# A change to a kernel

A Trainium2 kernel in raw Bass. Each change is traced through the code before it is run; then its result is given, and at the end why.

## The inputs

From the reference program:

~~~python
kernel_name = 'mk_vit_tower_cls_d2_tok_img1024_r4_02f7ba'
~~~

The reference program's inputs, by name, type and shape:

~~~text
x: float32 [64, 64, 64, 3]
cls_tok: float32 [1, 1, 256]
L0_tok_W: float32 [768, 256]
L0_attn_W_qkv: float32 [768, 256]
L0_attn_b_qkv: float32 [768]
L0_attn_W_out: float32 [256, 256]
L0_attn_b_out: float32 [256]
L0_ffn_in_proj_w: float32 [768, 256]
L0_ffn_in_proj_b: float32 [768]
L0_ffn_out_proj_w: float32 [256, 256]
L0_ffn_out_proj_b: float32 [256]
L0_ffn_gate_w: float32 [8, 256]
L0_ffn_gate_b: float32 [8]
L0_ffn_expert_w: float32 [8, 256, 256]
L0_ffn_expert_b: float32 [8, 256]
L0_ffn_ln1_w: float32 [256]
L0_ffn_ln1_b: float32 [256]
L0_ffn_ln2_w: float32 [256]
L0_ffn_ln2_b: float32 [256]
L1_attn_w_gate: float32 [256, 4]
L1_attn_w_q: float32 [256, 128]
L1_attn_w_k: float32 [4, 256, 128]
L1_attn_w_v: float32 [4, 256, 256]
L1_attn_w_gk1: float32 [4, 256, 16]
L1_attn_w_gk2: float32 [4, 16, 128]
L1_attn_b_gk: float32 [4, 128]
L1_attn_w_ks: float32 [256, 128]
L1_attn_w_vs: float32 [256, 256]
L1_attn_w_gk1s: float32 [256, 16]
L1_attn_w_gk2s: float32 [16, 128]
L1_attn_b_gks: float32 [128]
L1_attn_w_g: float32 [256, 256]
L1_attn_w_o: float32 [256, 256]
L1_attn_norm_w: float32 [64]
L1_ffn_Wr: float32 [256, 8]
L1_ffn_Wg: float32 [8, 256, 512]
L1_ffn_Wu: float32 [8, 256, 512]
L1_ffn_Wd: float32 [8, 512, 256]
L1_ffn_Sg: float32 [256, 512]
L1_ffn_Su: float32 [256, 512]
L1_ffn_Sd: float32 [512, 256]
~~~

## The kernel

This version passes the check below. Parts that the changes do not touch are left out, as marked.

~~~python
from contextlib import ExitStack
import concourse.bass as bass
from concourse import mybir
F32 = mybir.dt.float32
BF16 = mybir.dt.bfloat16
U32 = mybir.dt.uint32
ALU = mybir.AluOpType
ACT = mybir.ActivationFunctionType
AX = mybir.AxisListType
B, PATCHES, S = 64, 16, 17
E = 256
KC = E // 128
# ... lines 13 to 15 left out
TOK = SEQS * S
# ... lines 17 to 24 left out
PAIRM = MEM // 2
NE1, FF = 8, 512
EPS = 1e-5
# ... lines 28 to 78 left out
ARENA = {"tok": WIDTH["tok"], "patches": 2 * FC * TOK, "l0": WIDTH["l0"], "l0f": WIDTH["l0f"], "area0": AREA,
         "l1": WIDTH["l1"]}
EARLY = sum(w for k, w in ARENA.items() if k != "l1") // EW
FREED = 2
TAIL_TILES = 4
AHEAD = 4
WIDE = FF // 128 * TOK
def view(ap, off, *dims):
    return bass.AP(ap.tensor, ap.offset + off, [list(ap.ap[0])] + [list(d) for d in dims])
PLACES = {
    "pe": {
        "begin_first": (165.5, 414, 568.8, 641, 701.5),
        "front_first": (-440.7, -354.8, -310.1, -260.6, -258.5, -159, -132.9, -109, -77.5, -65.7, -61.1, -5, 20.8, 24.3, 51.7,
                        62.2, 117.2, 160.3, 204, 213.9, 231.6, 247.6, 270.2, 270.2, 309.9, 387.2),
        "back": (-258.9, -258.9, -258.9, -249.8, -233.7, -181.3, -128, -101.8, -30.8, -14.1, 15, 36, 36.6, 39, 41.4,
                 65, 108.8, 118.8, 124, 124, 142.4, 153.1, 196.7, 213.4, 239.1, 259.3),
        "begin": (339.6, 474.3, 523.5, 555.1, 747.1),
        "front": (-516.4, -308.9, -234.9, -226.4, -185, -159.9, -122.1, -20.5, 16.1, 27.5, 41.6, 79.5, 91.3, 161.1,
                  198.9, 220.4, 221.2, 234.4, 278.7, 279.9, 284.8, 311.2, 340.5, 375.7, 402.9, 440.3),
        "route": (298.7, 319.7, 392.8),
        "back_mid": (-271.6, -204, -181.9, -178.8, -176.2, -116.4, -73.1, -57.9, -47.5, 22.8, 67.4, 70.2, 70.2, 70.2, 75.1,
                     87.3, 113.9, 129.5, 150.7, 152.8, 164.9, 166.6, 215.3, 230.5, 246.8, 255.1),
        "front_last": (-584.8, -530.6, -220.5, -176.9, -138.1, -125.6, -68.2, -34.3, 56.3, 62.9, 100.5, 135.7, 135.7, 223.2,
                       234.7, 234.8, 237, 237, 242.9, 248.4, 261.7, 323, 350.3, 457.1, 516, 537.6),
        "route_mid": (286.5, 295.4, 409.9),
        "back_last": (-108.2, -108.2, -95, -88.8, -76.3, -71.9, -62, -59.3, -59.3, -49.3, -42.9, -39.5, -36.2, -33.1, -32.4,
                      -20.4, -6.3, -6.3, -6.2, -5.8, -5.2, -3.8, -1.2, 23.9, 52.5, 56),
        "route_last": (87, 117, 165.4),
# ... lines 107 to 142 stand in the diff
    "dve": {
        "begin_first": (603.9, 615, 795, 816.9),
        "front_first": (-531.3, -500.6, -461.8, -360.3, -217.4, -190.6, -150.3, -144.5, -144.5, -132.2, -102.6, -83, -27.5,
                        0.5, 22.1, 93.4, 236.5, 277.4, 320.1, 405.7, 456.4, 490.7, 638.5, 736.6, 787.2, 935.2),
        "back": (-452.2, -363.3, -300.6, -297.6, -249.6, -204, -176.9, -104.7, -6.2, 44.6, 126.7, 158, 193.8, 231.5,
                 313.7, 324.2),
        "begin": (551.7, 592.3, 707.7, 782),
        "front": (-487.4, -423.5, -387, -300, -250.7, -232.3, -196.9, -144.5, -92.8, 26.4, 56.1, 91.4, 119.4, 128.5,
                  183.9, 226.6, 274.7, 305, 425.2, 427, 438.6, 541.3, 577.4, 637.7, 679.4, 799.5),
        "route": (504.6, 527.9, 619),
        "back_mid": (-454.2, -439.3, -413.8, -339.5, -235.5, -130.4, -109.7, -97.9, -91.9, -52.8, -37.5, 31.5, 223.5,
                     334.9, 440.1, 497.4),
        "front_last": (-536.5, -485.1, -463.8, -422.2, -355.2, -289.1, -217.1, -127.5, -79.8, -44, 11.7, 20.2, 69.6, 71.3,
                       76.1, 100.6, 290.6, 320.1, 338.5, 534.1, 732.1, 750.8, 820.8, 858.3, 1063.2, 1141.2),
        "route_mid": (619.4, 653.6, 843.8),
        "back_last": (-124, -108.5, -106.4, -106.4, -79.6, -44.6, -39.7, -4.1, -2.6, 24, 25.7, 25.7, 38.7, 59.9, 113.4,
                      170.2),
        "route_last": (170.3, 170.3, 252.3),
        "shared": (-71.4, -58.6, -35, -20, 23, 25.8, 29.6, 87.4, 105.6, 131.5, 170.2, 357.2),
    },
}
class Steps:
    def __init__(self, eng, sem):
        self.eng, self.sem, self.n = eng, sem, 0
    def mark(self, ins):
        ins.then_inc(self.sem, 1)
        self.n += 1
    def wait(self):
        self.eng.wait_ge(self.sem, self.n)
    def end(self):
        self.wait()
        self.eng.sem_clear(self.sem)
# ... lines 175 to 184 left out
def in_turn(*parts):
    for p in parts:
        yield from p
def placed(places, half):
    for n, _ in enumerate(half):
        yield places[n]
def all_groups(eng, name, begin, front, back, route, shared, once=lambda: None):
    at = PLACES[name]
    b = lambda u, i, key="begin": placed(at[key], begin(u, i))
    f = lambda u, i, key="front": placed(at[key], front(u, i))
    k = lambda u, i, key="back": placed(at[key], back(u, i))
    r = lambda u, i, key="route": placed(at[key], route(u, i))
    weave(b(0, 0, "begin_first"))
    once()
    weave(f(0, 0, "front_first"), b(1, 0, "begin_first"))
# ... lines 200 to 202 left out
    weave(k(0, PAIRS - 1, "back_mid"), f(1, PAIRS - 1, "front_last"), r(0, PAIRS - 1, "route_mid"))
    weave(in_turn(k(1, PAIRS - 1, "back_last"), r(1, PAIRS - 1, "route_last")), placed(at["shared"], shared()))
def tower_kernel(nc, xp_d, packs_d, masks_d, experts_d, xs_d, out_d):
    with ExitStack() as ctx, ExitStack() as phase1:
        def keep(name, shape, dt=F32):
            return ctx.enter_context(nc.sbuf_tensor(name, shape, dt))
        def sb(name, shape, dt=F32):
            return phase1.enter_context(nc.sbuf_tensor(name, shape, dt))
        def sem(name):
            return ctx.enter_context(nc.semaphore(name))
        PS = [ctx.enter_context(nc.psum_tensor(f"ps{u}", [128, 4, 512], F32)) for u in (0, 1)]
        pack = {"route": keep("pack_route", [128, WIDTH["route"]])}
        h_all = keep("h_all", [128, GROUPS, E])
        held = keep("held", [128, NE1])
        xn_row = [keep(f"xn_row{u}", [128, E + MARKS]) for u in (0, 1)]
        row_u = [keep(f"row_u{u}", [128, 2], U32) for u in (0, 1)]
        xT_all = keep("xT_all", [128, KC * GROUPS * TOK])
        arena = keep("arena", [128, SLOTS * EW])
        used = 0
        for k, w in ARENA.items():
            pack[k] = arena[:, used:used + w]
            used += w
        area = sb("area", [128, AREA])
        pack["gk"] = area[:, 0:WIDTH["gk"]]
        xp = [pack["patches"][:, u * FC * TOK:(u + 1) * FC * TOK] for u in (0, 1)]
        C = {}
        for k, parts in PACKS.items():
            at = 0
            for name, w in parts:
                C[name] = pack[k][:, at:at + w]
                at += w
# ... lines 234 to 240 stand in the diff
        xn = [t[:, 0:E] for t in xn_row]
        xa = two("xa", [128, E])
        hb = two("hb", [128, E])
        xT = two("xT", [128, 4 * TOK])
        xTs = two("xT_by_step", [128, KC * 128])
        vS = two("v_padded", [128, H0 * 32])
        rdT = two("rdenT", [128, 2 * TOK])
        cT = two("cT", [128, TOK])
        qS, kS = two("q_shared", [128, TOK]), two("k_shared", [128, TOK])
        vsh = two("v_shared", [128, E])
        gs = two("silu_g", [128, E])
        ohT = two("combineT", [128, PAIRM * TOK])
        qM = two("q_mem", [128, MEM * SLOT])
        kM = two("k_mem", [128, MEM * SLOT])
        vM = two("v_mem", [128, PAIRM * E])
# ... lines 256 to 262 stand in the diff
        ssum, rsum = two("ssum", [128, 1]), two("rsum", [128, 1])
        mxh = two("mxh", [128, H0])
        nbq = [sb(f"minus_bq{k}", [128, KC]) for k in (0, 1)]
        c0, c1, cw = two("c0", [128, 8]), two("c1", [128, 8]), two("cw", [128, 8])
        mxp = two("mxp", [128, 8])
        p12, rp = two("p12", [128, 1]), two("rp", [128, 1])
        rt, w2, t9, s1, vd, code = (two(n, [128, 4]) for n in ("rt", "w2", "t9", "s1", "vd", "code"))
        ms, mse, rs4 = (two(n, [128, 4]) for n in ("ms", "mse", "rs4"))
        chose, both, place = two("chose", [128, 2 * NE1]), two("both", [128, NE1]), two("place", [128, NE1])
        pc, psum, rps = two("pc", [128, 2]), two("psum", [128, 1]), two("rps", [128, 1])
        row_f = two("row_f", [128, 2])
        U = [pack["area0"], area]
        SC = H0 * TOK
        dA = [U[u][:, 0:SC] for u in (0, 1)]
        kPT = [U[u][:, SC:2 * SC] for u in (0, 1)]
        qT = [U[u][:, 2 * SC:2 * SC + 2 * TOK] for u in (0, 1)]
        pT = [U[u][:, SC:2 * SC] for u in (0, 1)]
        rr = [U[u][:, SC:SC + E] for u in (0, 1)]
        rq = [U[u][:, SC + E:SC + 2 * E] for u in (0, 1)]
        acc = [U[u][:, 0:E] for u in (0, 1)]
        xg = [U[u][:, 0:512] for u in (0, 1)]
        OH = [U[u][:, 1024:1280] for u in (0, 1)]
        OHw = [U[u][:, 1280:1536] for u in (0, 1)]
        az = [U[u][:, 1536:1536 + DECAYS] for u in (0, 1)]
        qMh = [U[u][:, QM_AT:QS_AT] for u in (0, 1)]
        qSh = [U[u][:, QS_AT:EG_AT] for u in (0, 1)]
        egs = [U[u][:, EG_AT:AREA] for u in (0, 1)]
# ... lines 290 to 306 left out
        pool_ready = sem("pool_ready")
        own_f = {e: sem(f"{e}_front_step") for e in ("dve", "act")}
        own_b = {e: sem(f"{e}_back_step") for e in ("dve", "act")}
        stats, rstd_ready, norm = (
            {"a": sem(f"{n}_begin"), "f": sem(f"{n}_front"), "b": sem(f"{n}_back")} for n in (
                "stats", "rstd_ready", "norm"))
# ... lines 313 to 334 left out
        def nth(i, k, per_half, u):
            return i * (2 * per_half) + (u * per_half + k + 1)
# ... lines 337 to 339 left out
        ROOTS = 4
# ... lines 341 to 344 left out
        def _(sp):
# ... lines 346 to 354 left out
            sp.wait_ge(pool_ready, 3)
# ... lines 356 to 367 left out
            sp.wait_ge(stats["a"], nth(PAIRS - 1, 0, 1, 1))
# ... lines 369 to 379 left out
        def _(pe):
            mm, tp = nc.tensor.matmul, nc.tensor.transpose
            pe.wait_ge(landed["start"], 32)
            def turn(u, tk, half, blocks, bank=3):
                for c, s in enumerate(blocks):
                    last = tp(PS[u][:, bank, c * TOK:c * TOK + tk], s, C["turner"][:tk, :tk])
                last.then_inc(turned[half], 1)
# ... lines 387 to 408 left out
            def begin(u, i):
# ... lines 410 to 428 left out
            def front(u, i):
                tk = tokens(u, i)
                for k in (0, 1):
# ... lines 432 to 471 left out
                    for c in range(KC):
                        yield
                        pe.wait_ge((pt_act, pt_dve)[c], nth(i, k, 2, u))
                        for half in (0, 1):
                            for q in range(4):
                                hd = 8 * c + 2 * q + half
                                last = mm(PS[u][32 * q:32 * q + 32, 1, c * TOK:c * TOK + tk], C["ones_by_half"][:tk, half * 32:(half + 1) * 32],
                                          pT[u][:tk, hd * TOK:hd * TOK + tk], start=(half == 0), stop=(half == 1))
                        if c == KC - 1:
                            last.then_inc(rden, 1)
                        for half in (0, 1):
                            for q in range(4):
                                hd = 8 * c + 2 * q + half
                                last = mm(PS[u][32 * q:32 * q + 32, 0, c * TOK:c * TOK + tk], vS[u][:tk, hd * 32:(hd + 1) * 32],
                                          pT[u][:tk, hd * TOK:hd * TOK + tk], start=(half == 0), stop=(half == 1))
# ... lines 487 to 513 left out
            def back(u, i):
# ... lines 515 to 699 left out
                                  arena[:, 2 * KC * FF + f * E:2 * KC * FF + (f + 1) * E], start=(f == 0), stop=(f == FF // 128 - 1))
                    last.then_inc(sh_downed, 1)
                yield
                gated(0)
                yield
                upped(0)
                for n in range(1, TAIL_TILES):
                    yield
                    gated(n)
                    yield
                    downed(n - 1)
                    yield
                    upped(n)
                yield
                downed(TAIL_TILES - 1)
            def once():
                pe.wait_ge(landed["small"], 32)
                for n in range(GATES * KC):
                    j, c = divmod(n, KC)
                    last = mm(PS[1][:, n // 4, n % 4 * 128:(n % 4 + 1) * 128], C["wgk1T"][:LOW, j * E + c * 128:j * E + (c + 1) * 128],
                              C["wgk2"][:LOW, j * 128:(j + 1) * 128], start=True, stop=True)
                last.then_inc(fused, 1)
            all_groups(pe, "pe", begin, front, back, route, shared, once)
        @block.scalar
        def _(act):
            A = nc.scalar.activation
            nc.scalar.preload_act_table_set("natural_log_exp_and_others")
            act.wait_ge(landed["l0"], 16)
# ... lines 728 to 739 stand in the diff
                for n in (0, 1):
                    last = A(qT[u][:, n * TOK:n * TOK + tk], PS[u][:, 0, n * TOK:n * TOK + tk],
# ... lines 742 to 747 stand in the diff
            def front(u, i):
                tk = tokens(u, i)
                own = Steps(act, own_f["act"])
                for k in (0, 1):
                    if k == 1:
                        yield
                        copy_turn(u, "f", nth(i, 0, TF, u)).then_inc(turn_copied["f"], 1)
                        yield
                        act.wait_ge(x_kept[u], i + 1)
                        copy_turn(u, "f", nth(i, 1, TF, u), bank=0, to=2).then_inc(turn_copied["f"], 1)
                        yield from copy_q(u, tk, i, 1)
                    for b in range(4):
                        yield
                        act.wait_ge(maxed, nth(i, 4 * k + b, 8, u))
                        for hd in range(4 * b, 4 * b + 4):
                            last = A(dA[u][:tk, hd * TOK:hd * TOK + tk], PS[u][:tk, hd // 4, (hd % 4) * TOK:(hd % 4) * TOK + tk],
                                     ACT.Exp, scale=-1.0, bias=mxh[u][:tk, hd:hd + 1])
                        last.then_inc(exped, 1)
                    yield
                    act.wait_ge(p_turned, nth(i, 2 * k, 4, u))
                    turned_heads = [512, 2], [TOK, 4], [1, tk]
                    A(view(pT[u][:tk], 0, [4 * TOK, 2], [TOK, 4], [1, tk]), view(PS[u][:tk, 0, :], 0, *turned_heads), ACT.Copy).then_inc(pt_act, 1)
                    yield
                    act.wait_ge(rden, nth(i, k, 2, u))
                    rd = view(rdT[u][:], 0, [TOK, KC], [1, tk])
# ... lines 773 to 778 stand in the diff
                softmax_exp(u, tk, "f", nth(i, 0, 1, u), NE0, pr)
# ... lines 780 to 785 stand in the diff
                seqs = tk // S
                own = Steps(act, own_b["act"])
                def sigmoid_parts(g, dst):
                    own.mark(A(dst, g, ACT.Abs))
                    own.wait()
                    own.mark(A(dst, dst, ACT.Exp, scale=-1.0))
                    own.wait()
                    A(dst, dst, ACT.Ln, bias=1.0).then_inc(sig_out, 1)
                    yield
                    act.wait_ge(sig_in, nth(i, 0, 1, u))
                    A(dst, dst, ACT.Exp).then_inc(sig_out, 1)
                yield
                copy_turn(u, "b", nth(i, 0, TB, u)).then_inc(turn_copied["b"], 1)
                A(view(xTs[u][:], 0, [128, KC], [SEQS, S], [1, seqs]), view(PS[u][:, 3, :], 0, [TOK, KC], [1, S], [S, seqs]),
                  ACT.Copy).then_inc(by_step, 1)
                yield
                softmax_exp(u, tk, "b", nth(i, 0, 2, u), MEM, pr)
                yield
                act.wait_ge(gate["b"], nth(i, 0, 2, u))
                A(gs[u][:tk, :], PS[u][:tk, 1, 0:E], ACT.Copy).then_inc(g_copied, 1)
                yield
                act.wait_ge(sh_prod, nth(i, 0, 1, u))
                A(qS[u][:], PS[u][:, 2, 0:TOK], ACT.Copy, scale=QSCALE1)
                A(kS[u][:], PS[u][:, 2, TOK:2 * TOK], ACT.Copy).then_inc(sh_copied, 1)
                yield
                act.wait_ge(vs_prod, nth(i, 0, 1, u))
                A(vsh[u][:TOK, :], PS[u][:TOK, 3, 0:E], ACT.Copy).then_inc(sh_copied, 1)
                yield
                act.wait_ge(g_copied, nth(i, 0, 1, u))
                yield from sigmoid_parts(gs[u][:tk, :], egs[u][:tk, :])
# ... lines 816 to 823 left out
                A(qM[u][:], PS[u][:, 1, 0:256], ACT.Copy, scale=QSCALE1)
# ... lines 825 to 829 left out
                own.mark(A(az[u], az[u], ACT.Exp, scale=-1.0))
                own.wait()
                A(az[u], az[u], ACT.Ln, bias=1.0).then_inc(lned, 1)
                yield
                act.wait_ge(vm_prod, nth(i, 0, 1, u))
                A(vM[u][:], PS[u][:, 2, :], ACT.Copy).then_inc(qm_copied, 1)
                def mem_exp(mp):
                    act.wait_ge(exponents, nth(i, mp, PAIRM, u))
                    for side in (0, 1):
                        m = 2 * mp + side
                        last = A(U[u][:, m * MCOLS:(m + 1) * MCOLS], PS[u][:, side, 0:MCOLS], ACT.Exp, scale=1.0 / GATE_NORM)
                    last.then_inc(dexped_m, 1)
                def sh_exp(b, bank):
                    lo, hi = S_BANKS[b]
                    act.wait_ge(sh_exponents, nth(i, b, SB, u))
                    A(U[u][:, lo:hi], PS[u][:, bank, 0:hi - lo], ACT.Exp, scale=1.0 / GATE_NORM).then_inc(dexped, 1)
                yield
                mem_exp(0)
                yield
                sh_exp(0, 2)
                yield
                sh_exp(1, 3)
                yield
                mem_exp(1)
                yield
                sh_exp(2, 2)
                yield
                act.wait_ge(om_prod, nth(i, 0, 1, u))
# ... lines 858 to 863 stand in the diff
                yield
                copy_turn(u, "b", nth(i, 2, TB, u), bank=1, to=2).then_inc(turn_copied["b"], 1)
                yield
                softmax_exp(u, tk, "b", nth(i, 1, 2, u), NE1, pr)
            def shared():
                for n in range(TAIL_TILES):
                    e, g = sh_e[n % 2], PS[0][:, 3 * (n % 2), 0:WIDE]
                    yield
                    act.wait_ge(sh_gated, n + 1)
                    A(e, g, ACT.Abs).then_inc(sh_act, 1)
                    act.wait_ge(sh_act, 2 * n + 1)
                    A(e, e, ACT.Exp, scale=-1.0).then_inc(sh_act, 1)
                    act.wait_ge(sh_act, 2 * n + 2)
                    A(e, e, ACT.Ln, bias=1.0).then_inc(sh_logged, 1)
                    yield
                    act.wait_ge(sh_low, n + 1)
                    A(e, e, ACT.Exp).then_inc(sh_sig, 1)
            def once():
                act.wait_ge(fused, 1)
                for b in range(2):
                    A(wgk[:, b * 512:(b + 1) * 512], PS[1][:, b, :], ACT.Copy)
                A(wgk[:, 1024:GATES * KC * 128], PS[1][:, 2, 0:GATES * KC * 128 - 1024], ACT.Copy).then_inc(fuse_copied, 1)
            all_groups(act, "act", begin, front, back, route, shared, once)
        @block.gpsimd
        def _(pool):
            G = nc.gpsimd
            for u in UU:
                G.memset(vS[u][:], 0.0)
                G.memset(lg4[u][:], FAR)
# ... lines 893 to 898 stand in the diff
            G.memset(held[:], -1.0).then_inc(pool_ready, 1)
            pool.wait_ge(landed["start"], 32)
            for n, t in enumerate((blank, *xn_row)):
                G.tensor_copy(t[:, E:], C["row_marks"][:, n * MARKS:(n + 1) * MARKS]).then_inc(pool_ready, 1)
            for u in UU:
                pool.sem_inc(xn_free[u], 1)
# ... lines 905 to 916 stand in the diff
                    yield
                    pool.wait_ge(landed["l0"], 16)
                    if k == 0:
                        pool.wait_ge(norm["a"], nth(i, 0, 1, u))
# ... lines 921 to 932 stand in the diff
                pool.wait_ge(onehot, nth(i, 0, 1, u))
                G.tensor_tensor(view(OHw[u][:tk], 0, [SLOT, MEM], [1, SLOT]), view(OH[u][:tk], 0, [SLOT, MEM], [1, SLOT]),
                                view(w2[u][:tk], 0, [1, MEM], [0, SLOT]), ALU.mult).then_inc(weighted, 1)
                yield
                pool.wait_ge(landed["late"], 32)
                pool.wait_ge(sh_copied, nth(i, 0, 2, u))
                G.tensor_tensor(view(qSh[u], 0, [H1, TOK], [1, H1]), view(qS[u][:], 0, [1, TOK], [0, H1]),
                                view(C["hsel"], 0, [0, TOK], [1, H1]), ALU.mult).then_inc(q_spread, 1)
                yield
                pool.wait_ge(qm_copied, nth(i, 0, 2, u))
                G.tensor_tensor(view(qMh[u], 0, [SLOTS_USED * H1, MEM], [H1, SLOTS_USED], [1, H1]), view(qM[u][:], 0, [SLOT, MEM], [1, SLOTS_USED], [0, H1]),
                                view(C["hsel"], 0, [0, MEM], [0, SLOTS_USED], [1, H1]), ALU.mult).then_inc(q_spread, 1)
                for p, steps in enumerate(S_PARTS):
                    at, wide = S_AT[p]
                    yield
                    pool.wait_ge(dexped, nth(i, max(p - 1, 0), SB, u))
                    e = view(U[u][:], at, [wide, len(steps)], [1, wide])
                    G.tensor_tensor(e, e, view(kS[u][:], 0, [0, len(steps)], [1, wide]), ALU.mult).then_inc(sh_pairs, 1)
                yield
                pool.wait_ge(landed["late"], 32)
                pool.wait_ge(gs_ready, nth(i, 0, 1, u))
                G.tensor_tensor(gs[u][:tk, :], gs[u][:tk, :], C["norm_w"][:tk, :], ALU.mult).then_inc(gs_scaled, 1)
# ... lines 955 to 962 stand in the diff
                pool.wait_ge(turn_copied["b"], nth(i, 2, TB, u))
                G.tensor_copy(view(xT_all[:], (2 * i + u) * TOK, [GROUPS * TOK, KC], [1, TOK]),
                              view(xT[u][:], 2 * TOK, [TOK, KC], [1, TOK])).then_inc(x_kept[u], 1)
                if (u, i) == (1, PAIRS - 1):
                    return
                pool.wait_ge(cleared, (NE1 + 1) * 16)
                pool.wait_ge(placed_rows[u], i + 2)
                for j in (0, 1):
                    G.indirect_dma_start(xs_d, bass.IndirectOffsetOnAxis(row_u[u][:tk, j:j + 1], 0),
                                         xn_row[u][:tk, :], None).then_inc(scattered[u], 16)
            all_groups(pool, "pool", begin, front, back, route, lambda: ())
        @block.vector
        def _(dve):
            V = nc.vector
            TT, TS, STT = V.tensor_tensor, V.tensor_scalar, V.scalar_tensor_tensor
            dve.wait_ge(pool_ready, 5)
            dve.wait_ge(landed["start"], 32)
            def statistics(own, u, tk, half, src):
# ... lines 981 to 993 stand in the diff
                return STT(dst[u][:tk, :], src[u][:tk, :], rstd[u][:tk, :], C[b][:tk, :], ALU.mult, ALU.add)
            def two_largest(own, u, tk, half, n, x):
                own.wait()
                own.mark(V.max(mx8[u][:tk, :], x[u][:tk, :]))
                own.wait()
                TS(d8[u][:tk, 0:n], x[u][:tk, 0:n], mx8[u][:tk, 0:1], None, ALU.subtract).then_inc(logits[half], 1)
                own.mark(V.max_index(ix[u][:tk, :], mx8[u][:tk, :], x[u][:tk, :]))
                own.wait()
                own.mark(V.tensor_copy(ixf[u][:tk, :], ix[u][:tk, 0:2]))
                own.wait()
            def inverse_sum(own, u, tk, half, value):
                dve.wait_ge(softmaxed[half], value)
                own.mark(V.reciprocal(rsum[u][:tk, :], ssum[u][:tk, :]))
            def split_keys(u, tk, i, k):
                yield
                dve.wait_ge(landed["l0"], 16)
                dve.wait_ge(qkv[k], nth(i, k, 3, u))
                for c in range(KC):
                    last = STT(view(kPT[u], 2 * c * TOK, [TOK, 2], [1, tk]), view(PS[u][:, 1, :], c * TOK, [0, 2], [1, tk]),
                               C[f"bqk{k}"][:, 2 + c:3 + c], view(C["headmask"], 0, [1, 2], [0, tk]), ALU.add, ALU.mult)
                last.then_inc(k_split[k], 1)
            def copy_v(u, tk, i, k):
                yield
                dve.wait_ge(qkv[k], nth(i, 2 - 2 * k, 3, u))
                pairs = [2 * D0, 8], [D0, 2], [1, D0]
                TT(view(vS[u][:tk], 0, [64, 8], [48, 2], [1, D0]), view(PS[u][:tk, 2, :], 0, *pairs),
                   view(C[f"bv{k}"][:tk], 0, *pairs), ALU.add).then_inc(v_copied[k], 1)
            def begin(u, i):
                own = Steps(dve, own_b["dve"])
                yield
                dve.wait_ge(tok_used[u], i + 1)
                own.mark(TT(h[u][:TOK, :], PS[u][:TOK, 2, 0:E], C["cls_rows"][:TOK, :], ALU.add))
                statistics(own, u, TOK, "a", h)
                yield
                dve.wait_ge(rstd_ready["a"], nth(i, 0, 1, u))
                normalize(u, TOK, "a", h, xa)
                own.end()
                yield from split_keys(u, TOK, i, 0)
                yield from copy_v(u, TOK, i, 0)
            def front(u, i):
                tk = tokens(u, i)
                own = Steps(dve, own_f["dve"])
                mark, wait = own.mark, own.wait
                for k in (0, 1):
                    if k == 1:
                        yield from copy_v(u, tk, i, 1)
                        yield from split_keys(u, tk, i, 1)
                    for b in range(4):
                        yield
                        dve.wait_ge(scores, nth(i, 4 * k + b, 8, u))
                        V.tensor_reduce(mxh[u][:tk, 4 * b:4 * b + 4], view(PS[u][:tk, b, :], 0, [TOK, 4], [1, tk]), AX.X, ALU.min).then_inc(maxed, 1)
                    yield
                    dve.wait_ge(p_turned, nth(i, 2 * k + 1, 4, u))
                    V.tensor_copy(view(pT[u][:tk], 8 * TOK, [4 * TOK, 2], [TOK, 4], [1, tk]),
# ... lines 1048 to 1059 left out
                    mark(TT(dst[u][:tk, :], PS[u][:tk, 1, 0:E], hb[u][:tk, :], ALU.add))
                    statistics(own, u, tk, "f", dst)
                    if k == 0:
                        yield
                        dve.wait_ge(rstd_ready["f"], nth(i, 0, ROOTS, u))
# ... lines 1065 to 1071 left out
                        TT(view(rr[u][:tk], 1, [2, 128]), view(rq[u][:tk], 1, [2, 128]), view(rr[u][:tk], 1, [2, 128]), ALU.add).then_inc(roped, 1)
                    else:
                        yield
                        dve.wait_ge(landed["late"], 32)
                        weighted_norm(own, u, tk, nth(i, 1, ROOTS, u), xn, xa, "ln1_w", "ln1_b").then_inc(norm["f"], 1)
                yield
                dve.wait_ge(gate["f"], nth(i, 0, 1, u))
                mark(TT(lg[u][:tk, :], PS[u][:tk, 0, 0:NE0], C["b_gate0"][:tk, :], ALU.add))
                two_largest(own, u, tk, "f", NE0, lg)
                mark(TS(c0[u][:tk, :], C["eight"][:tk, :], ixf[u][:tk, 0:1], None, ALU.is_equal))
                wait()
                mark(STT(c1[u][:tk, :], C["eight"][:tk, :], ixf[u][:tk, 1:2], c0[u][:tk, :], ALU.is_equal, ALU.add))
# ... lines 1084 to 1087 left out
                for j in range(4):
                    yield
                    for e in range(2):
# ... lines 1091 to 1098 left out
                        ins = STT(acc[u][:tk, :], PS[u][:tk, 1 + j % 3, e * E:(e + 1) * E], cw[u][:tk, 2 * j + e:2 * j + e + 1],
                                  (xa if (j, e) == (0, 0) else acc)[u][:tk, :], ALU.mult, ALU.add)
# ... lines 1101 to 1107 left out
                mark(TT(acc[u][:tk, :], acc[u][:tk, :], PS[u][:tk, 0, 256:512], ALU.add))
                statistics(own, u, tk, "f", acc)
                yield
                mark(weighted_norm(own, u, tk, nth(i, 2, ROOTS, u), acc, xa, "ln2_w", "ln2_b"))
                wait()
                mark(TT(h[u][:tk, :], h[u][:tk, :], xa[u][:tk, :], ALU.add))
                statistics(own, u, tk, "f", h)
                own.end()
            def back(u, i):
                tk = tokens(u, i)
                own = Steps(dve, own_b["dve"])
# ... lines 1119 to 1126 left out
                dve.wait_ge(rstd_ready["f"], nth(i, 3, ROOTS, u))
# ... lines 1128 to 1130 left out
                mark(V.tensor_copy(lg4[u][:tk, 0:MEM], PS[u][:tk, 1, E:E + MEM]))
                two_largest(own, u, tk, "b", MEM, lg4)
                mark(TS(t9[u][:tk, :], C["eight"][:tk, 0:MEM], ixf[u][:tk, 0:1], None, ALU.is_equal))
                wait()
                STT(rt[u][:tk, :], C["eight"][:tk, 0:MEM], ixf[u][:tk, 1:2], t9[u][:tk, :], ALU.is_equal, ALU.add).then_inc(routed, 1)
# ... lines 1136 to 1141 left out
                mark(V.tensor_reduce(p12[u][:tk, :], c0[u][:tk, 0:MEM], AX.X, ALU.add))
                wait()
                mark(V.reciprocal(rp[u][:tk, :], p12[u][:tk, :]))
                wait()
                mark(TS(w2[u][:tk, :], c0[u][:tk, 0:MEM], rp[u][:tk, :], None, ALU.mult))
# ... lines 1147 to 1149 left out
                mark(TS(t9[u][:tk, :], PS[u][:tk, 0, 12:16], -float(SLOTS_USED), 0.0, ALU.add, ALU.max))
# ... lines 1151 to 1155 left out
                mark(STT(code[u][:tk, :], s1[u][:tk, :], C["seq9"][:tk, :], vd[u][:tk, :], ALU.add, ALU.mult))
# ... lines 1157 to 1159 left out
                yield from sigmoid(gs[u][:tk, :], egs[u][:tk, :])
# ... lines 1161 to 1163 left out
                TT(lgz[u][:], PS[u][:, 3, 0:DECAYS], C["bgk"], ALU.add).then_inc(z_ready, 1)
# ... lines 1165 to 1197 left out
                mark(V.tensor_copy(oS[u][:tk, :], PS[u][:tk, 2, 0:E]))
# ... lines 1199 to 1201 left out
                mark(V.tensor_reduce(ms[u][:tk, :], view(sq[u][:tk], 0, [DV, H1], [1, DV]), AX.X, ALU.add))
                wait()
                TS(mse[u][:tk, :], ms[u][:tk, :], 1.0 / DV, EPS, ALU.mult, ALU.add).then_inc(rms_ms, 1)
# ... lines 1205 to 1213 left out
                TT(view(h_all[:tk], (2 * i + u) * E, [1, E]), h[u][:tk, :], PS[u][:tk, 1, 0:E], ALU.add)
                mark(TT(h[u][:tk, :], h[u][:tk, :], PS[u][:tk, 1, 0:E], ALU.add))
                statistics(own, u, tk, "b", h)
                yield
                dve.wait_ge(rstd_ready["b"], nth(i, 0, 1, u))
                normalize(u, tk, "b", h, xn)
                own.end()
            def route(u, i):
                tk = tokens(u, i)
                own = Steps(dve, own_r)
# ... lines 1224 to 1226 left out
                mark(V.tensor_copy(lg[u][:tk, :], PS[u][:tk, 0, 0:NE1]))
# ... lines 1228 to 1232 left out
                TT(both[u][:tk, :], chose[u][:tk, 0:NE1], chose[u][:tk, NE1:2 * NE1], ALU.add).then_inc(chosen, 1)
                V.tensor_copy(xn_row[u][:tk, FIRST:FIRST + 1], ixf[u][:tk, 0:1])
                yield
                inverse_sum(own, u, tk, "b", nth(i, 1, 2, u))
                mark(V.max(mxp[u][:tk, :], pr[u][:tk, :]))
                wait()
                mark(TS(pc[u][:tk, :], mxp[u][:tk, 0:2], rsum[u][:tk, :], None, ALU.mult))
# ... lines 1240 to 1242 left out
                TS(xn_row[u][:, ROW:ROW + 1], xn_row[u][:, ROW:ROW + 1], float(2 * TOK), None, ALU.add)
                mark(STT(psum[u][:tk, :], pc[u][:tk, 0:1], 1e-20, pc[u][:tk, 1:2], ALU.add, ALU.add))
                mark(TT(place[u][:tk, :], held[:tk, :], PS[u][:tk, 0, 16:16 + NE1], ALU.add))
                wait()
                mark(V.reciprocal(rps[u][:tk, :], psum[u][:tk, :]))
                mark(TT(held[:], held[:], PS[u][:, 0, 24:24 + NE1], ALU.add))
# ... lines 1249 to 1252 left out
                mark(V.tensor_reduce(row_f[u][:tk, :], chose2, AX.X, ALU.add))
                wait()
                mark(STT(row_f[u][:tk, :], ixf[u][:tk, :], float(REGION), row_f[u][:tk, :], ALU.mult, ALU.add))
                wait()
                V.tensor_copy(row_u[u][:tk, :], row_f[u][:tk, :]).then_inc(placed_rows[u], 1)
                own.end()
            def shared():
                for n in range(TAIL_TILES):
# ... lines 1261 to 1272 left out
                    TT(h_all[:TOK, n, :], h_all[:TOK, n, :], PS[0][:TOK, 2, 0:E], ALU.add).then_inc(sh_added, 1)
            all_groups(dve, "dve", begin, front, back, route, shared)
# ... lines 1275 to 1277 left out
def expert_phase(nc, ctx, PS, C, arena, w_landed, h_all, xT_all, held, xn_last, row_last, placed_last, shared_added, scattered, out_stored, experts_d, xs_d, out_d):
    def sb(name, shape, dt=F32):
        return ctx.enter_context(nc.sbuf_tensor(name, shape, dt))
    def sem(name):
        return ctx.enter_context(nc.semaphore(name))
    over, nt, tend, moved = sb("over", [128, NE1 * FULL]), *(sb(n, [128, NE1]) for n in ("nt", "tend", "moved"))
    tno, first = sb("tile_expert", [128, TILES]), sb("is_first", [128, TILES])
    weight, row_no = sb("row_weight", [128, TILES]), sb("row_no", [128, TILES], U32)
    past, tef, teu = sb("past", [128, TILES * NE1]), sb("tef", [128, TILES]), sb("teu", [128, TILES], mybir.dt.int32)
    steps_, trf, tru = sb("row_steps", [128, TILES * NE1]), sb("tile_row_f", [128, TILES]), sb("tile_row_u", [128, TILES], mybir.dt.int32)
    xs = [sb(f"xs{n}", [128, E + MARKS]) for n in range(AHEAD)]
    xsT, eg, hm, hmT, y = ([sb(f"{n}{u}", [128, w]) for u in (0, 1)]
# ... lines 1290 to 1414 left out
    def _(act):
        A = nc.scalar.activation
# ... lines 1417 to 1420 left out
        def log_part(t):
            e = inner_of(t, eg[t % 2][:])
            act.wait_ge(astep, 2 * t + 1)
            A(e, e, ACT.Exp, scale=-1.0).then_inc(astep, 1)
            act.wait_ge(astep, 2 * t + 2)
            A(e, e, ACT.Ln, bias=1.0).then_inc(logged, 1)
        def sigmoid(t):
            e = inner_of(t, eg[t % 2][:])
            act.wait_ge(lowered, t + 1)
            A(e, e, ACT.Exp).then_inc(sigmoided, 1)
# ... lines 1431 to 1433 left out
        def copy_y(t):
# ... lines 1435 to 1438 left out
            if routed(t):
                act.wait_ge(row_marked, j + 1)
                A(y[t % 2][:], PS[t % 2][:, 0, 256:512], ACT.Copy, scale=weight[:, j:j + 1]).then_inc(y_copied, 1)
# ... lines 1442 to 1459 left out
    def _(pool):
        G = nc.gpsimd
        pool.wait_ge(placed_last, PAIRS + 1)
        for j in (0, 1):
            G.indirect_dma_start(xs_d, bass.IndirectOffsetOnAxis(row_last[:LAST_TOK, j:j + 1], 0), xn_last[:LAST_TOK, :],
                                 None).then_inc(scattered[1], 16)
        pool.wait_ge(out_stored, GROUPS * 16)
        for t in range(ALL):
# ... lines 1468 to 1471 left out
            if is_shared(t):
                first, n = tokens_of(j)
                G.dma_start(out_d[first:first + n, :], y[t % 2][:n, :], accum_op=ALU.add).then_inc(y_stored[t % 2], 16)
            else:
                G.indirect_dma_start(out_d, bass.IndirectOffsetOnAxis(row_no[:, j:j + 1], 0), y[t % 2][:], None,
                                     bounds_check=B * S - 1, oob_is_err=False, compute_op=ALU.add).then_inc(y_stored[t % 2], 16)
    @block.vector
    def _(dve):
        V = nc.vector
        TT, TS, STT = V.tensor_tensor, V.tensor_scalar, V.scalar_tensor_tensor
# ... lines 1482 to 1490 left out
        link(V.tensor_reduce(nt[T, :], view(over[T], 0, [FULL, NE1], [1, FULL]), AX.X, ALU.add))
        link(V.tensor_tensor_scan(tend[T, :], C["step_e"][T, :], nt[T, :], 0.0, ALU.mult, ALU.add))
        link(TS(moved[T, :], nt[T, :], -128.0, float(REGION), ALU.mult, ALU.add))
        link(TT(view(past[T], 0, [NE1, TILES], [1, NE1]), view(C["tile_no"][T], 0, [1, TILES], [0, NE1]),
                view(tend[T], 0, [0, TILES], [1, NE1]), ALU.is_ge))
        link(V.tensor_reduce(tef[T, :], view(past[T], 0, [NE1, TILES], [1, NE1]), AX.X, ALU.add))
        link(TT(view(steps_[T], 0, [NE1, TILES], [1, NE1 - 1]), view(past[T], 0, [NE1, TILES], [1, NE1 - 1]),
                view(moved[T], 0, [0, TILES], [1, NE1 - 1]), ALU.mult))
        link(V.tensor_reduce(trf[T, :], view(steps_[T], 0, [NE1, TILES], [1, NE1 - 1]), AX.X, ALU.add))
        link(TT(trf[T, :], trf[T, :], C["tile_row"][T, :], ALU.add))
        link(TS(trf[T, :], trf[T, :], float(NE1 * REGION), None, ALU.min))
        link(V.tensor_copy(tru[T, :], trf[T, :]))
        link(TS(tno[T, :], tef[T, :], float(NE1 - 1), None, ALU.min))
        link(TS(tef[T, :], tno[T, :], 1.0, float(EW), ALU.add, ALU.mult))
        V.tensor_copy(teu[T, :], tef[T, :]).then_inc(tables, 1)
        def copy_rows(t):
# ... lines 1507 to 1509 left out
            V.tensor_copy(xsT[u][:], PS[u][:, 0, 0:256]).then_inc(r_copied, 1)
            at = slice(j, j + 1)
            V.tensor_copy(row_no[:, at], x[:, ROW:ROW + 1])
            link(STT(first[:, at], x[:, FIRST:FIRST + 1], tno[:, at], x[:, DW:DW + 1], ALU.is_equal, ALU.mult))
            TT(weight[:, at], first[:, at], x[:, W1:W1 + 1], ALU.add).then_inc(row_marked, 1)
# ... lines 1515 to 1536 left out
def _pack_arrays(inp, np):
# ... lines 1538 to 1559 left out
    half = np.arange(64) // 32
    a["ones_by_half"] = row((np.arange(64) % 32 // D0 == half).astype(f))
# ... lines 1562 to 1583 left out
    bias = np.zeros((128, PAIRM + 1, 128), f)
    bias[:, :PAIRM] = inp["L1_attn_b_gk"].reshape(PAIRM, 2, 1, 128).repeat(SLOT, 2).transpose(1, 2, 0, 3).reshape(128, PAIRM, 128)
    bias[SLOT - 1::SLOT, :PAIRM] = FAR
    bias[:TOK, PAIRM], bias[TOK, PAIRM] = inp["L1_attn_b_gks"], FAR
    a["bgk"] = bias.reshape(128, -1)
# ... lines 1589 to 1635 left out
def kernel(**inputs):
# ... lines 1637 to 1639 left out
    from concourse.bass_utils import run_bass_kernel_spmd as run
# ... lines 1641 to 1671 left out
~~~

## The check

Each version is built for the chip and then run in the instruction-level simulator with its race detector on. The run must end, and the outputs must be finite and agree with the reference within bounds. A version can fail by a data race, a semaphore race, a deadlock, NaN or inf, wrong values, a read of memory that it has not written, or a refusal by the build. The simulator fills memory that was never written with NaN and refuses most reads of bytes that still belong to an earlier tile.

## Change 1, to the kernel above

~~~diff
--- before.py
+++ after.py
@@ -107,36 +107,36 @@
         "shared": (-121.4, -121.4, -121.4, -54.4, -37.3, -8.1, 9.9, 43.2, 47.9, 54.9, 66.8, 166.7),
     },
     "act": {
-        "begin_first": (111.9, 191.1),
-        "front_first": (-465.8, -443.4, -443.4, -326.3, -287.8, -233.6, -221.3, -184.1, -120.8, -103.8, -90.6, -89.6, -78.6,
-                        -74.5, -74.5, -73.8, -72.9, 9.8),
+        "begin_first": (111.8, 111.9, 191.1),
+        "front_first": (-465.8, -443.4, -443.4, -326.3, -287.8, -233.6, -221.4, -221.3, -184.1, -120.8, -103.8, -90.6, -89.6,
+                        -78.6, -74.5, -74.5, -73.9, -73.8, -72.9, 9.8, 19.8, 69.8),
         "back": (-217.1, -210.2, -204.5, -166, -154.9, -154.9, -72.9, -1.5, 28.5, 29.4, 58.3, 58.3, 58.5, 60.5, 89.9,
-                 89.9, 102.8, 120.9, 131.6),
-        "begin": (224.3, 402.6),
-        "front": (-494.3, -214.1, -195.6, -191.8, -175.1, -98.9, 37, 66, 92.8, 105, 105, 111, 115.9, 124.8, 130.9, 137,
-                  160.3, 179.6),
+                 89.9, 102.8, 120.9, 131.6, 141.6),
+        "begin": (224.2, 224.3, 402.6),
+        "front": (-494.3, -214.1, -195.6, -191.8, -175.1, -98.9, 36.9, 37, 66, 92.8, 105, 105, 111, 115.9, 124.8, 130.9,
+                  136.9, 137, 160.3, 179.6, 189.6, 239.6),
         "route": (165.2, 171.6),
         "back_mid": (-377.8, -339.4, -296.4, -252.7, -243.7, -202.4, -193.8, -172.7, -148.9, -148.9, -133.4, -111.3,
-                     -104.8, -89.1, -89.1, -89.1, -89.1, -80.2, 23.1),
-        "front_last": (-494.7, -394, -306.4, -287.6, -258.8, -242, -145.8, -130.5, -87.8, -86.9, -80.4, -46.4, -20.9, -6.6,
-                       -3.6, 7.6, 85.7, 221.8),
+                     -104.8, -89.1, -89.1, -89.1, -89.1, -80.2, 23.1, 33.1),
+        "front_last": (-494.7, -394, -306.4, -287.6, -258.8, -242, -145.9, -145.8, -130.5, -87.8, -86.9, -80.4, -46.4, -20.9,
+                       -6.6, -3.6, 7.5, 7.6, 85.7, 221.8, 231.8, 281.8),
         "route_mid": (39.1, 93.9),
         "back_last": (-165.5, -127.9, -124.1, -105.3, -98, -90.9, -90.9, -77, -74.5, -33.3, -28.6, -13.7, -7.5, -7.5, -7.5,
-                      -7.5, 9.5, 10.3, 19.5),
+                      -7.5, 9.5, 10.3, 19.5, 22.5),
         "route_last": (79.1, 89),
         "shared": (-141.8, -72.2, -70.3, -20.1, 10.1, 16.7, 50.8, 73.5),
     },
     "pool": {
-        "begin_first": (33.5,),
-        "front_first": (-350.7, -256.4, -240.5, -22.7, 75.2, 390.9),
-        "back": (-513, -470.7, -288.3, -264.1, -240.7, -228.2, -207.5, -180.9, -152.8, 29.1),
-        "begin": (-92,),
-        "front": (-423.4, -365.6, -217, -8.4, 83, 197),
+        "begin_first": (),
+        "front_first": (-350.7, -240.5),
+        "back": (-513, -470.7, -288.3, -264.1, -240.7, -228.2, -207.5, -180.9, -152.8),
+        "begin": (),
+        "front": (-423.4, -217),
         "route": (69.9,),
-        "back_mid": (-432, -394.1, -380.7, -252.4, -237.4, -232.9, -227.9, -197.3, -108.2, -7.9),
-        "front_last": (-553.5, -419.8, -182.9, -62.1, 109.7, 204.9),
+        "back_mid": (-432, -394.1, -380.7, -252.4, -237.4, -232.9, -227.9, -197.3, -108.2),
+        "front_last": (-553.5, -182.9),
         "route_mid": (34.9,),
-        "back_last": (-88.9, 4.5, 4.5, 30.5, 48.7, 67.9, 69.6, 69.6, 75.5, 99.5),
+        "back_last": (-88.9, 4.5, 4.5, 30.5, 48.7, 67.9, 69.6, 69.6, 75.5),
         "route_last": (127.2,),
         "shared": (),
     },
@@ -234,7 +234,7 @@
         masks = sb("masks", [128, 3 * TOK], BF16)
         blank = sb("blank_row", [128, E + MARKS])
         wgk = sb("gate_weights", [128, GATES * KC * 128])
-        roots = sb("roots", [128, 4])
+        roots, eps = sb("roots", [128, 4]), sb("eps", [128, 1])
         def two(name, shape, dt=F32):
             return [sb(f"{name}{u}", shape, dt) for u in (0, 1)]
         h = two("h", [128, E])
@@ -256,7 +256,7 @@
         lgz = two("log_decay", [128, DECAYS])
         AbM = two("a_mem", [128, PAIRM * H1 * 128])
         AbS = two("a_shared", [128, H1 * TOK])
-        st, mv, ve, rstd = two("st", [128, 6]), two("mv", [128, 2]), two("ve", [128, 1]), two("rstd", [128, 1])
+        st, mv, lv, rstd = two("st", [128, 6]), two("mv", [128, 2]), two("log_var", [128, 1]), two("rstd", [128, 1])
         lg, lg4, d8, pr, mx8 = (two(n, [128, 8]) for n in ("lg", "lg4", "d8", "pr", "mx8"))
         ix = two("ix", [128, 8], U32)
         ixf = two("ixf", [128, 2])
@@ -728,12 +728,18 @@
             for k in (0, 1):
                 A(nbq[k][:], C[f"bqk{k}"][:, 0:KC], ACT.Copy, scale=-float(D0) ** -0.5).then_inc(bias_scaled, 1)
             act.wait_ge(bias_scaled, 2)
+            act.wait_ge(pool_ready, 3)
             def copy_turn(u, half, value, bank=3, to=0):
                 act.wait_ge(turned[half], value)
                 return A(xT[u][:, to * TOK:(to + 2) * TOK], PS[u][:, bank, 0:2 * TOK], ACT.Copy)
             def softmax_exp(u, tk, half, value, n, dst):
                 act.wait_ge(logits[half], value)
                 A(dst[u][:tk, 0:n], d8[u][:tk, 0:n], ACT.Exp, accum_out=ssum[u][:tk, :]).then_inc(softmaxed[half], 1)
+            def inverse_root(own, u, tk, half, value):
+                act.wait_ge(stats[half], value)
+                own.mark(A(lv[u][:tk, :], mv[u][:tk, 1:2], ACT.Ln, bias=eps[:tk, :]))
+                own.wait()
+                A(rstd[u][:tk, :], lv[u][:tk, :], ACT.Exp, scale=-0.5).then_inc(rstd_ready[half], 1)
             def copy_q(u, tk, i, k):
                 yield
                 act.wait_ge(qkv[k], nth(i, k + 1, 3, u))
@@ -742,6 +748,10 @@
                              ACT.Identity, bias=nbq[k][:, n:n + 1], scale=-float(D0) ** -0.5)
                 last.then_inc(q_copied[k], 1)
             def begin(u, i):
+                own = Steps(act, own_b["act"])
+                yield
+                inverse_root(own, u, TOK, "a", nth(i, 0, 1, u))
+                own.end()
                 yield
                 copy_turn(u, "a", nth(i, 0, 1, u)).then_inc(turn_copied["a"], 1)
                 yield from copy_q(u, TOK, i, 0)
@@ -773,6 +783,8 @@
                     own.mark(A(rd, view(PS[u][:, 1, :], 0, [TOK, KC], [1, tk]), ACT.Ln))
                     own.wait()
                     A(rd, rd, ACT.Exp, scale=-1.0).then_inc(rden_copied, 1)
+                    yield
+                    inverse_root(own, u, tk, "f", nth(i, k, ROOTS, u))
                 yield
                 copy_turn(u, "f", nth(i, 2, TF, u)).then_inc(turn_copied["f"], 1)
                 yield
@@ -780,6 +792,9 @@
                 yield
                 act.wait_ge(c_turned, nth(i, 0, 1, u))
                 A(cT[u][:NE0, :], PS[u][:NE0, 0, 128:128 + TOK], ACT.Copy).then_inc(c_copied, 1)
+                for n in (2, 3):
+                    yield
+                    inverse_root(own, u, tk, "f", nth(i, n, ROOTS, u))
                 own.end()
             def back(u, i):
                 tk = tokens(u, i)
@@ -858,6 +873,8 @@
                 A(oM[u][:], PS[u][:, 1, :], ACT.Copy).then_inc(om_copied, 1)
                 yield
                 copy_turn(u, "b", nth(i, 1, TB, u)).then_inc(turn_copied["b"], 1)
+                yield
+                inverse_root(own, u, tk, "b", nth(i, 0, 1, u))
                 own.end()
             def route(u, i):
                 tk = tokens(u, i)
@@ -893,6 +910,7 @@
                 G.memset(AbM[u][:], 0.0)
                 G.memset(AbS[u][:], 0.0)
             G.memset(roots[:], -0.5)
+            G.memset(eps[:], EPS)
             for u in UU:
                 G.memset(xTs[u][:], 0.0)
             G.memset(blank[:, 0:E], 0.0).then_inc(pool_ready, 1)
@@ -905,12 +923,8 @@
                 pool.sem_inc(placed_rows[u], 1)
                 pool.sem_inc(x_kept[u], 1)
             pool.wait_ge(pool_ready, 5)
-            def inverse_root(u, tk, half, value):
-                pool.wait_ge(stats[half], value)
-                G.tensor_tensor(rstd[u][:tk, :], ve[u][:tk, :], roots[:tk, 0:1], ALU.pow).then_inc(rstd_ready[half], 1)
             def begin(u, i):
-                yield
-                inverse_root(u, TOK, "a", nth(i, 0, 1, u))
+                yield from ()
             def front(u, i):
                 tk = tokens(u, i)
                 for k in (0, 1):
@@ -921,12 +935,6 @@
                     else:
                         pool.wait_ge(norm["f"], nth(i, 0, LNF, u))
                     G.tensor_tensor(hb[u][:tk, :], (h, xa)[k][u][:tk, :], C[f"bo{k}"][:tk, :], ALU.add).then_inc(res_ready, 1)
-                    yield
-                    inverse_root(u, tk, "f", nth(i, k, ROOTS, u))
-                yield
-                inverse_root(u, tk, "f", nth(i, 2, ROOTS, u))
-                yield
-                inverse_root(u, tk, "f", nth(i, 3, ROOTS, u))
             def back(u, i):
                 tk = tokens(u, i)
                 yield
@@ -955,8 +963,6 @@
                 yield
                 pool.wait_ge(rms_ms, nth(i, 0, 1, u))
                 G.tensor_tensor(rs4[u][:tk, :], mse[u][:tk, :], roots[:tk, 0:4], ALU.pow).then_inc(rms_ready, 1)
-                yield
-                inverse_root(u, tk, "b", nth(i, 0, 1, u))
             def route(u, i):
                 tk = tokens(u, i)
                 yield
@@ -981,13 +987,11 @@
                 own.wait()
                 own.mark(V.bn_stats(st[u][:tk, :], src[u][:tk, :]))
                 own.wait()
-                own.mark(V.bn_aggr(mv[u][:tk, :], st[u][:tk, :]))
-                own.wait()
-                TS(ve[u][:tk, :], mv[u][:tk, 1:2], EPS, None, ALU.add).then_inc(stats[half], 1)
+                V.bn_aggr(mv[u][:tk, :], st[u][:tk, :]).then_inc(stats[half], 1)
             def normalize(u, tk, half, src, dst):
                 TS(dst[u][:tk, :], src[u][:tk, :], mv[u][:tk, 0:1], rstd[u][:tk, :], ALU.subtract, ALU.mult).then_inc(norm[half], 1)
             def weighted_norm(own, u, tk, value, src, dst, w, b):
-                own.wait()
+                dve.wait_ge(stats["f"], value)
                 own.mark(STT(src[u][:tk, :], src[u][:tk, :], mv[u][:tk, 0:1], C[w][:tk, :], ALU.subtract, ALU.mult))
                 own.wait()
                 dve.wait_ge(rstd_ready["f"], value)
~~~

### Trace

1. The diff, in order.
 - PLACES: the act lists gain one entry in begin, four in front and one in back. The pool lists lose one, four and one.
 - SBUF: `eps` [128,1] is new, and `ve` becomes `lv`, also [128,1].
 - ACT setup: `act.wait_ge(pool_ready, 3)` and a new `inverse_root` (Ln, own wait, Exp, `rstd_ready`).
 - ACT begin, front and back: the root pieces are added, with `own_b["act"]` now also used in begin.
 - Pool: memset of `eps`; all `inverse_root` pieces are removed and begin is empty.
 - DVE: `statistics` ends at bn_aggr, which increments `stats`; `weighted_norm` waits on `stats["f"]`.

2. Who writes `eps` before ACT reads it? `G.memset(eps[:], EPS)` stands before the blank memset. `pool_ready` counts blank memset 1, held 2, blank marks 3, xn_row marks 4 and 5, all on Pool. The Trainium skill (GPSIMD Engine Reference) says an instruction completes only when all eight cores are done, and each core finishes its share before the next instruction. A count of 3 therefore covers the eps memset. The third increment needs `landed["start"]`, and nothing printed makes that depend on ACT. This closes.

3. Operands. The Ln input is `mv[:,1:2]` with bias `eps[:tk,:]`, a [P,1] pointer in SBUF. Exp takes scale -0.5 and gives exp(-0.5·ln(var+eps)), which is (var+eps)^-0.5. The loaded set `natural_log_exp_and_others` holds both functions. Variance is at least 0, so the Ln argument is at least about 1e-5. Values are fine. SBUF grows by four bytes a partition plus any padding.

4. Same-engine dependence. Ln is marked, own.wait follows, and Exp reads `lv`. A later Ln overwrites `lv` only after a later `stats`. DVE waits on `rstd_ready` for root n before producing the statistics of n+1 on that u: begin waits at its second piece, front at n=0, 1 and 2, and back for n=3. So `mv`, `lv` and `rstd` are not overwritten early.

5. Does removing `own.wait()` in `weighted_norm` lose the bn_aggr dependence? bn_aggr now increments `stats["f"]`, and the wait value is nth(i,1,4,u) or nth(i,2,4,u). For u=0, i=0 these are 2 and 3, exactly the counts after the second and third statistics. For u=1, i=0 they are 6 and 7. The earlier marks on src were waited inside `statistics`. This closes.

6. Can `own_b["act"]` be shared by begin and back? begin marks, waits for 1 and clears inside one piece, because `inverse_root` has no yield and `own.end()` follows at once. It could only clash with a back woven in the same call. DVE already shares its `own_b` across begin and back, with a yield in the middle. The middle weave calls are left out, so nothing more can be said there.

7. List lengths. ACT front yields: k=0 gives 4+1+1+1 = 7; k=1 gives 3+7 = 10; then 3 and 2, total 22. The lists front_first, front and front_last each have 22. begin yields 3 and its lists have 3. The back lists grow from 19 to 20 for one new yield. Pool front yields 2 against lists of 2. No index error.

8. Order in the ACT stream. `weave(f(0, 0, "front_first"), b(1, 0, "begin_first"))` interleaves the pieces by place. The body of `weave` is left out; the ascending numbers in each list and the per-half lookup are read as a merge on these keys. In front_first the last two entries, 19.8 and 69.8, are roots n=2 and n=3. begin_first starts at 111.8, the root of begin(1,0). So ACT issues root f2, root f3, then root a for u=1. Root f3 waits `stats["f"]` ≥ nth(0,3,4,0) = 4.

9. Who makes `stats["f"]` reach 4, and when? DVE front ends with `statistics(own, u, tk, "f", acc)`, a yield, then `weighted_norm`, the h add and `statistics(... h)`. The piece after the final yield takes the last place of DVE front_first. That list has 13+13 = 26 entries, the last 935.2. The n=2 statistics fall in the piece before it, at 787.2. Neither is before the begin pieces.

10. DVE begin_first is (603.9, 615, 795, 816.9). The piece at 603.9 makes `stats["a"]` = 2 for u=1. The piece at 615 runs `dve.wait_ge(rstd_ready["a"], nth(0,0,1,1))`, a wait for 2. Between them and the end of front stand 638.5, 736.6, 787.2 and 935.2, all later in the DVE queue. So DVE stops at 615 until ACT does root a for u=1.

11. Does ACT get there? ACT stands at 19.8, waiting `stats["f"]` ≥ 3, which DVE gives at 787.2, or at best at 69.8 waiting for 4, which DVE gives at 935.2. Root a at 111.8 is behind both. DVE 615 waits on ACT 111.8, ACT 69.8 waits on DVE 935.2, and DVE 935.2 is behind DVE 615. The cycle is closed.

12. Was the cycle there before? Pool held the roots: begin_first was 33.5 and front_first had n=2 at 75.2 and n=3 at 390.9. The begin root was thus issued first, then DVE 615 passed, then the two late roots. That order also supports reading the places as merge keys. The new keys reverse it.

13. A middle trip, taking begin woven with front as in the first: ACT front has n=2 at 189.6 and n=3 at 239.6, with begin at 224.2. DVE begin waits at 592.3, while the n=2 statistics are at 679.4. ACT root f2 blocks ahead of root a, the same cycle. In front_last the late roots, 231.8 and 281.8, stand after every back and route key, so no such block arises there.

14. Weighing. Data ordering, semaphore counts, values and space hold on the printed lines. The ACT/DVE cycle in the first weave of front with begin lies in fixed program order, so timing cannot avoid it. The only reservation is the unprinted body of `weave`. The forecast is that the kernel stops with ACT waiting on `stats["f"]` and DVE on `rstd_ready["a"]`.

Verdict before the run: it deadlocks (chance of passing: 8 in 100).

### Result

The version deadlocked.

~~~text
DeadlockException: Deadlock detected!
simulate(): machine quiescent with 15 timeline(s) still parked — deadlock:
  Core 0: DVE waits for ACT, ACT waits for DVE.
  Core 0: DVE is stuck at I-6033 (TensorScalarPtr, kernel.py:992): rstd_ready_begin (Sem140) is 1 and must be >= 2. ACT I-4044 (Activation, kernel.py:742) would add 1, but comes 6 instructions after I-4032, where ACT is stuck; 8 more instructions would add to it.
  Core 0: ACT is stuck at I-4032 (Activation, kernel.py:740): stats_front (Sem138) is 2 and must be >= 3. DVE I-6052 (BNStatsA
~~~

## Trying a fix

Steps 8 to 11 found it. ACT I-4032, held at `stats_front` 2 of 3, is root n=2 at place 19.8; DVE I-6033, held at `rstd_ready_begin` 1 of 2, is the normalize at 615. Root a at 111.8 would add the missing 1. Step 13's twin, 189.6 before 224.2, needs the same cure: late roots after begin.

~~~diff
--- before.py
+++ after.py
@@ -110,10 +110,10 @@
         "begin_first": (111.8, 111.9, 191.1),
         "front_first": (-465.8, -443.4, -443.4, -326.3, -287.8, -233.6, -221.4, -221.3, -184.1, -120.8, -103.8, -90.6, -89.6,
-                        -78.6, -74.5, -74.5, -73.9, -73.8, -72.9, 9.8, 19.8, 69.8),
+                        -78.6, -74.5, -74.5, -73.9, -73.8, -72.9, 9.8, 201.1, 251.1),
         "back": (-217.1, -210.2, -204.5, -166, -154.9, -154.9, -72.9, -1.5, 28.5, 29.4, 58.3, 58.3, 58.5, 60.5, 89.9,
                  89.9, 102.8, 120.9, 131.6, 141.6),
         "begin": (224.2, 224.3, 402.6),
         "front": (-494.3, -214.1, -195.6, -191.8, -175.1, -98.9, 36.9, 37, 66, 92.8, 105, 105, 111, 115.9, 124.8, 130.9,
-                  136.9, 137, 160.3, 179.6, 189.6, 239.6),
+                  136.9, 137, 160.3, 179.6, 412.6, 462.6),
         "route": (165.2, 171.6),
         "back_mid": (-377.8, -339.4, -296.4, -252.7, -243.7, -202.4, -193.8, -172.7, -148.9, -148.9, -133.4, -111.3,
~~~

ACT now issues root a, the begin turn copy and the q copy before roots n=2 and n=3, so DVE can pass 615 and 592.3 and reach the late statistics. The lists keep 22 ascending entries, and neither counts nor space change. The risk is a second cycle hidden behind this one: root n=0 stands on ACT behind back pieces whose PE and DVE sources are partly left out. That weighs moderately. Chance of passing: 66 in 100.

The patched version passed the check.

The patched version passed; it was not run on a chip. The patch cures the fault by reordering ACT alone and keeps every root there. Roots n=2 and n=3 also go behind the begin turn copy and q copy, though this cycle needs only root a ahead of them. The run does not prove the `front` hunk alone. The hidden cycle that the forecast feared, over partly left-out back pieces, did not appear. `front_last` needed no mending.

## Why change 1 failed

The rule comes from the code's issue order: on an in-order engine a wait may not stand ahead of the increment that another engine needs before it can satisfy that wait. Pool protected these lines before the change, with the begin root at 33.5, ahead of the late roots at 75.2 and 390.9. By the Trainium skill (PSUM page), ScalarE and VectorE queues are strict FIFO, so the chip would hang too (not run).

The trace in hindsight. The forecast of the trace was right. Steps 8 to 11 decided it, and the stop is step 11's first alternative, the wait for `stats["f"]` ≥ 3. Step 11's second alternative, ACT at 69.8, cannot be reached, because the count of 3 that ACT needs first comes at DVE 787.2, itself behind 615. The last sentence of step 9 is too wide: 787.2 stands behind the begin pieces at 603.9 and 615 but ahead of those at 795 and 816.9. Only the piece at 615 matters, and step 10 has it right. Step 8 rested on the left-out body of `weave`, read as a merge on keys; the message and the patched version, which alters keys alone, bear that reading out. Step 13 assumed a left-out weave of front with begin. The stop came earlier, so no run shows that second block, though the patched version moves those keys too. Step 6 left the clash over `own_b["act"]` open; the patched version keeps the sharing and passed, so the simulator accepts it.

To carry over. When semaphore-waiting work moves to another in-order engine, write out the issue order of each engine involved and check that no wait stands ahead of an increment that another engine needs before it can satisfy that wait.
